# A change to a kernel

A Trainium2 kernel in raw Bass. Each change is traced through the code before it is run; then its result is given, and at the end why.

## The inputs

From the reference program:

~~~python
kernel_name = 'mk_gnn_ffn_d1_gnn_r8_1d964c'
~~~

The reference program's inputs, by name, type and shape:

~~~text
x: float32 [1250, 768]
src: int32 [20000]
dst: int32 [20000]
edge_type_4: int32 [20000]
L0_gnn_W1: float32 [4, 768, 768]
L0_gnn_root1: float32 [768, 768]
L0_gnn_b1: float32 [768]
L0_gnn_W2: float32 [4, 768, 768]
L0_gnn_root2: float32 [768, 768]
L0_gnn_b2: float32 [768]
L0_gnn_W3: float32 [4, 768, 768]
L0_gnn_root3: float32 [768, 768]
L0_gnn_b3: float32 [768]
L0_ffn_enc_w: float32 [768, 64]
L0_ffn_enc_b: float32 [64]
L0_ffn_sw_w: float32 [64, 8]
L0_ffn_sw_b: float32 [8]
L0_ffn_w1: float32 [8, 768, 64]
L0_ffn_b1: float32 [8, 64]
L0_ffn_w2: float32 [8, 64, 768]
L0_ffn_b2: float32 [8, 768]
~~~

## The kernel

This version passes the check below. Parts that the changes do not touch are left out, as marked.

~~~python
import concourse.bass as bass
from concourse import mybir
from contextlib import ExitStack
NODES = 1250
D = 768
EDGES = 20000
RELS = 4
LAYERS = 3
EXPERTS = 8
RANK = 64
ROWS = 125
TILES = NODES // ROWS
# ... lines 13 to 24 stand in the diff
T_TILES = 2 * TILES
XS = 16.0
WS = 1024.0
EPS = 1e-5
def gnn_ffn(nc, x, src, dst, etype, conv_w, conv_b, enc_w, enc_b, sw_w, sw_b, w1, b1, w2, b2, out):
    fp32, fp16, i32 = mybir.dt.float32, mybir.dt.float16, mybir.dt.int32
    ALU = mybir.AluOpType
    ACT = mybir.ActivationFunctionType
    AX = mybir.AxisListType
    ds = bass.ds
    ctx = ExitStack()
    with ctx:
        ctx.enter_context(nc.allow_non_contiguous_dma(reason="small constant loads"))
        def sb(name, shape, dt):
            return ctx.enter_context(nc.sbuf_tensor(name, shape, dt))
# ... lines 40 to 46 stand in the diff
        w_stage = sb("w_stage", [128, 2, KD, HALF], fp32)
        w_sb = sb("w_sb", [128, 2, 2, KD, HALF], fp16)
# ... lines 49 to 67 stand in the diff
        enc_bs = sb("enc_bs", [128, 1], fp32)
        sw_ws = sb("sw_ws", [128, EXPERTS], fp32)
# ... lines 70 to 76 stand in the diff
        exps = sb("exps", [128, 2, EXPERTS], fp32)
        route = sb("route", [128, 5, 2], fp32)
# ... lines 79 to 82 left out
        edge_room = xT[:, 0, :, :, :].rearrange("p k t n -> p (k t n)").bitcast(fp32)
        PE_ = 2 * CHUNK
# ... lines 85 to 100 stand in the diff
        w1_f = stage_flat[:, 0:KD * HID].rearrange("p (k n) -> p k n", k=KD)
        enc_f = stage_flat[:, KD * HID:KD * (HID + RANK)].rearrange("p (k n) -> p k n", k=KD)
        w_flat = w_sb[:, :, :, :, :].rearrange("p a b k n -> p (a b k n)")
        w1s = w_flat[:, 0:2 * KD * HID].rearrange("p (b k n) -> p b k n", b=2, k=KD)
        at = 2 * KD * HID
# ... lines 106 to 110 left out
        TOK = 256
        hid = free[:, 0:2 * KH * TOK].rearrange("p (b k n) -> p b k n", b=2, k=KH)
        at = 2 * KH * TOK
# ... lines 114 to 116 left out
        at += 2 * KH * TOK
        x_enc = free[0:RANK, at:at + 2 * TOK].bitcast(fp32)
# ... lines 119 to 139 stand in the diff
        w_ready = [sem("w_ready_0"), sem("w_ready_1")]
        bias_loaded = sem("bias_loaded")
        bias_scaled = sem("bias_scaled")
        ln_step = sem("ln_step")
        ln_root = sem("ln_root")
        staged = sem("staged")
        x_done = sem("x_done")
        h_high = sem("h_high")
        x_free = sem("x_free")
# ... lines 149 to 172 left out
        gated_high = sem("gated_high")
        hid_ready = sem("hid_ready")
# ... lines 175 to 181 stand in the diff
            for i, a in enumerate((src, dst, etype)):
                sp.dma_start(edge_i[:, i, :], a.rearrange("(p n) -> p n", p=PAIRS)).then_inc(edges_loaded, 16)
            x_tiles = x.rearrange("(t p) d -> p t d", p=ROWS)
            sp.dma_start(acc[0:ROWS, :, :], x_tiles).then_inc(x_loaded, 16)
            def load_w(layer, m, half):
                mat = conv_w[ds(layer, 1), m, :, half * HALF:(half + 1) * HALF]
                sp.dma_start(w_stage[:, half, :, :],
                             mat.rearrange("a (k p) n -> p (a k) n", p=128)).then_inc(w_loaded[half], 16)
# ... lines 190 to 196 stand in the diff
            for j in range(2):
# ... lines 198 to 215 stand in the diff
            def load_counts(layer, r):
                sp.wait_ge(g_done, (layer * RELS + r - 1) * 2 * TILES)
                sp.dma_start(counts[:, r % 2, :], counts_dram[r]).then_inc(counts_loaded[r % 2], 16)
# ... lines 219 to 256 left out
            with sp.Fori(1, TILES // 2) as tp:
                for j in range(2):
                    sp.wait_ge(residual, 2 * tp + j - 1)
                    load_x_again(2 * tp + j, j)
            with sp.Fori(0, TILES) as t:
                sp.wait_ge(out_added, 2 + 2 * t + 2)
# ... lines 263 to 318 stand in the diff
                for k in range(KD // 2):
                    tr = pe.transpose(t_bank[parity][:, k * 128:k * 128 + ROWS],
                                      stage[0:ROWS, j, k * 128:(k + 1) * 128], ident[0:ROWS, 0:ROWS])
                tr.then_inc(t_done, 1)
            def transpose_normalised(first, turn):
                with pe.Fori(0, TILES) as t:
# ... lines 325 to 354 stand in the diff
                    pe.wait_ge(w_ready[half], layer * MATS + u // 2 + 1)
                    if u == 0:
                        pe.wait_ge(t_free, 2 + (layer + 1) * T_TILES)
                    for j in range(2):
# ... lines 359 to 377 stand in the diff
                mm.then_inc(g_done, 1)
            def wait_product_g(layer, r, half):
                pe.wait_ge(x_free, 2 + layer * X_TILES + (2 * r + half + 3) * TILES)
# ... lines 381 to 387 left out
            def product_g_last(layer, half):
# ... lines 389 to 397 left out
                        turn(t - 1, 1 - parity)
                counts_tile(layer, r, half, TILES - 1, 1)
# ... lines 400 to 406 stand in the diff
                        product_g(layer, r, half)
                        product_x(layer, 2 * r + 4 + half)
                for half in range(2):
                    if last:
# ... lines 411 to 423 stand in the diff
                for k in range(KD):
                    for a, b in ((0, 0), (1, 0), (0, 1)):
                        mm = pe.matmul(bank_ap, weights[:, a, k, cols], tokens(b, k, c),
# ... lines 427 to 476 left out
            with pe.Fori(1, TILES // 2) as c:
                tokens_front(c, False)
# ... lines 479 to 486 stand in the diff
            dve.sem_inc(out_added, 2)
            for s in range(2):
                dve.sem_inc(counts_loaded[s], 16)
            dve.wait_ge(edges_loaded, 48)
            dve.scalar_tensor_tensor(key_f, edge_i[:, 1, :], float(RELS), edge_i[:, 2, :],
# ... lines 492 to 537 stand in the diff
                tile = acc[R, ds(t, 1), :].rearrange("p a (b n) -> p (a b) n", b=2)
# ... lines 539 to 572 left out
            def normalise(first):
                with dve.Fori(0, TILES) as t:
                    for j in range(2):
                        dve.tensor_scalar(stage[R, j, :],
                                          acc[R, ds(t, 1), j * HALF:(j + 1) * HALF].rearrange("p a n -> p (a n)"),
                                          mean_var[R, ds(t, 1), 0], rstd[R, 3, ds(t, 1)],
                                          ALU.subtract, ALU.mult).then_inc(staged, 1)
# ... lines 580 to 583 left out
                statistics(t)
# ... lines 585 to 605 stand in the diff
                dve.scalar_tensor_tensor(w_sb[:, half, 1, :, :], w_stage[:, half, :, :], WS,
                                         w_sb[:, half, 0, :, :], ALU.mult, ALU.subtract)\
# ... lines 608 to 625 stand in the diff
                    for j in range(2):
# ... lines 627 to 629 left out
                        dve.scalar_tensor_tensor(lo_, x_bank[j][R, 0:HALF], DOWN, hi,
                                                 ALU.mult, ALU.subtract).then_inc(x_free, 1)
            def add_messages(layer, r, half, t, parity, target):
# ... lines 633 to 638 stand in the diff
                cols = slice(half * HALF, (half + 1) * HALF)
                tile = acc[R, ds(t, 1), cols].rearrange("p a n -> p (a n)")
                dve.scalar_tensor_tensor(tile if target is None else target, g_bank[parity][R, 0:HALF],
                                         inv_deg[R, ds(t, 1), r], tile,
                                         ALU.mult, ALU.add).then_inc(g_free, 1)
# ... lines 644 to 647 left out
            def add_last_relation(layer, half):
                r = RELS - 1
                def add(t, parity):
# ... lines 651 to 658 left out
                add(TILES - 1, 1)
# ... lines 660 to 670 stand in the diff
                for r in range(RELS - 1):
# ... lines 672 to 677 left out
                for half in range(2):
                    if last:
# ... lines 680 to 690 stand in the diff
            dve.wait_ge(ffn_high, 1)
# ... lines 692 to 718 left out
            def token_routes(c):
# ... lines 720 to 731 left out
                for j in range(2):
                    ins = dve.scalar_tensor_tensor(rank[R, j, :], logits[R, j, :], route[R, largest, j:j + 1],
# ... lines 734 to 773 left out
        def _(act):
            R = slice(0, ROWS)
            def high_of_tile(half, t, parity, count, func):
                act.wait_ge(t_done, count + 1)
                ks = slice(half * KD // 2, (half + 1) * KD // 2)
# ... lines 779 to 787 left out
            def root(first):
# ... lines 789 to 811 stand in the diff
                act.activation(w_sb[:, half, 0, :, :], w_stage[:, half, :, :], ACT.Copy, scale=WS)\
                   .then_inc(w_high, 1)
            def high_of_next_weights(layer, u):
                act.wait_ge(x_done, layer * X_TILES + (u + 1) * TILES)
# ... lines 816 to 822 stand in the diff
                    for j in range(2):
                        t = 2 * tp + j
                        act.wait_ge(x_done, layer * X_TILES + u * TILES + t + 1)
                        act.activation(h[R, half, 0, ds(t, 1), :].rearrange("p a n -> p (a n)"),
                                       x_bank[j][R, 0:HALF], ACT.Copy, scale=1.0 / WS).then_inc(h_high, 1)
            def high_of_last_relation(layer, half):
                with act.Fori(0, TILES // 2) as tp:
                    for j in range(2):
                        high_of_tile(half, 2 * tp + j, j, (layer + 1) * T_TILES + half * TILES + 2 * tp + j, ACT.Relu)
# ... lines 832 to 837 stand in the diff
                if not last:
# ... lines 839 to 875 left out
def kernel(x, src, dst, edge_type_4, L0_gnn_W1, L0_gnn_root1, L0_gnn_b1, L0_gnn_W2, L0_gnn_root2, L0_gnn_b2,
# ... lines 877 to 883 left out
                        ((L0_gnn_root1, L0_gnn_W1), (L0_gnn_root2, L0_gnn_W2), (L0_gnn_root3, L0_gnn_W3))])
# ... lines 885 to 891 stand in the diff
        arrays[f"in_{name}"] = a
# ... lines 893 to 897 left out
~~~

## The check

Each version is built for the chip and then run in the instruction-level simulator with its race detector on. The run must end, and the outputs must be finite and agree with the reference within bounds. A version can fail by a data race, a semaphore race, a deadlock, NaN or inf, wrong values, a read of memory that it has not written, or a refusal by the build. The simulator fills memory that was never written with NaN and refuses most reads of bytes that still belong to an earlier tile. The race detector takes semaphore waits and drains, with what follows from them, as order. Queue order serves between TensorE's matmuls and transposes, except in the row-tile case below; on another engine it does not order a compute instruction's write after an earlier compute instruction's read, whatever the distance. It also counts as data races, when nothing orders them, two engines on one PSUM bank and 32-partition quadrant, reads included; two matmuls from different row tiles of one tiling mode into one bank and quadrant; and two Pool instructions in which different Q7 cores both read or both write the same 16 partitions, the cores being counted from each operand's start partition. A wait on an engine's compute instruction covers its earlier compute instructions. Most reads of SBUF or PSUM bytes last written under another tensor's name are refused, padding included.

## Change 1, to the kernel above

~~~diff
--- before.py
+++ after.py
@@ -13,12 +13,17 @@
 KD = D // 128
 HALF = D // 2
 PAIRS = 80
-CHUNK = EDGES // (2 * PAIRS)
-GROUP_DST = 25
+CHUNKS = 2 * PAIRS
+CHUNK = EDGES // CHUNKS
+GROUP_DST = 32
 GROUP = GROUP_DST * RELS
-GROUPS = NODES // GROUP_DST
-SRC_COLS = NODES + 4
-CNT = TILES * NODES + 4
+GROUPS = -(-NODES // GROUP_DST)
+COUNTED = GROUPS + 1
+SRC_PART = 418
+SRC_COLS = 3 * SRC_PART
+DSTS = GROUPS * GROUP_DST
+CNT = TILES * DSTS
+HOTS = 3
 MATS = RELS + 1
 X_TILES = 2 * MATS * TILES
 G_TILES = 2 * RELS * TILES
@@ -40,7 +45,7 @@
         def sem(name):
             return ctx.enter_context(nc.semaphore(name))
         counts_dram = nc.dram_tensor("counts_scratch", (RELS, 128, CNT), fp16, kind="Internal").ap()
-        deg_dram = nc.dram_tensor("deg_scratch", (NODES * RELS,), fp32, kind="Internal").ap()
+        inv_dram = nc.dram_tensor("inv_deg_scratch", (DSTS * RELS,), fp32, kind="Internal").ap()
         counts = sb("counts", [128, RELS, CNT], fp16)
         xT = sb("xT", [128, 2, KD, TILES, 128], fp16)
         acc = sb("acc", [128, TILES, D], fp32)
@@ -49,19 +54,26 @@
         bias = sb("bias", [128, D], fp32)
         stage = sb("stage", [128, 2, HALF], fp32)
         ident = sb("ident", [128, 128], fp32)
-        key_t = sb("key_t", [128, 2, PAIRS], fp32)
-        src_t = sb("src_t", [128, 2, PAIRS], fp32)
+        ident16 = sb("ident16", [128, 128], fp16)
+        key_t = sb("key_t", [128, CHUNKS], fp32)
+        src_t = sb("src_t", [128, CHUNKS], fp32)
+        hot_src = sb("hot_src", [128, HOTS, SRC_COLS], fp16)
+        hot_key = sb("hot_key", [128, HOTS, GROUP], fp16)
+        iota_src = sb("iota_src", [128, SRC_COLS], fp16)
+        iota_key = sb("iota_key", [128, GROUP], fp16)
+        zeros = sb("zeros", [128, 128], fp16)
+        group_counts = sb("group_counts", [128, 2, SRC_COLS], fp16)
+        deg_k = sb("deg_k", [128, COUNTED], fp32)
         inv_deg = sb("inv_deg", [128, TILES, RELS], fp32)
-        group_lo = sb("group_lo", [128, GROUPS], fp32)
-        pair_up = sb("pair_up", [128, 1], fp32)
-        pair_down = sb("pair_down", [128, 1], fp32)
-        key_min = sb("key_min", [128, 1], fp32)
-        key_max = sb("key_max", [128, 1], fp32)
-        meets = sb("meets", [128, 4, GROUPS], fp32)
-        before = sb("before", [128, GROUPS + 1], fp32)
+        group_lo = sb("group_lo", [128, COUNTED], fp32)
+        chunk_up = sb("chunk_up", [128, 2], fp32)
+        chunk_down = sb("chunk_down", [128, 2], fp32)
+        key_min = sb("key_min", [128, 2], fp32)
+        key_max = sb("key_max", [128, 2], fp32)
+        before = sb("before", [128, COUNTED + 1], fp32)
         ends = sb("ends", [128, 4], fp32)
-        starts = sb("starts", [1, 2, GROUPS + 1], fp32)
-        table = sb("table", [1, 2, GROUPS + 1], i32)
+        starts = sb("starts", [1, 2, COUNTED + 1], fp32)
+        table = sb("table", [1, 2, COUNTED + 1], i32)
         stats = sb("stats", [128, TILES, 2, 6], fp32)
         mean_var = sb("mean_var", [128, TILES, 2], fp32)
         rstd = sb("rstd", [128, 4, TILES], fp32)
@@ -70,7 +82,6 @@
         sw_bs = sb("sw_bs", [128, 2, EXPERTS], fp32)
         b1s = sb("b1s", [128, EXPERTS // 2], fp32)
         descending = sb("descending", [128, EXPERTS], fp32)
-        pick = sb("pick", [EXPERTS, EXPERTS // 2, 128], fp32)
         logits = sb("logits", [128, 2, EXPERTS], fp32)
         rank = sb("rank", [128, 2, EXPERTS], fp32)
         gate = sb("gate", [128, 2, EXPERTS], fp32)
@@ -85,16 +96,13 @@
         edge_i = edge_room[0:PAIRS, 0:3 * PE_].bitcast(i32).rearrange("p (a n) -> p a n", a=3)
         key_f = edge_room[0:PAIRS, 3 * PE_:4 * PE_]
         src_f = edge_room[0:PAIRS, 4 * PE_:5 * PE_]
-        hot_room = w_stage[:, 1, :, :].rearrange("p k n -> p (k n)").bitcast(fp16)
-        hot_src = [hot_room[:, i * SRC_COLS:(i + 1) * SRC_COLS] for i in range(2)]
-        iota_src = hot_room[:, 2 * SRC_COLS:3 * SRC_COLS]
-        at = 3 * SRC_COLS
-        hot_key = [hot_room[:, at + i * GROUP:at + (i + 1) * GROUP] for i in range(2)]
-        iota_key = hot_room[:, at + 2 * GROUP:at + 3 * GROUP]
-        ones = hot_room[:, at + 3 * GROUP:at + 3 * GROUP + 128]
-        zeros = hot_room[:, at + 3 * GROUP + 128:at + 3 * GROUP + 256]
-        assert at + 3 * GROUP + 256 <= 2 * KD * HALF
-        deg_row = acc[0:1, :, :].rearrange("p t n -> p (t n)")[:, 0:NODES * RELS]
+        at = 5 * PE_
+        above, meets = (edge_room[0:PAIRS, at + 2 * i * COUNTED:at + 2 * (i + 1) * COUNTED]
+                        .rearrange("p (c g) -> p c g", c=2) for i in range(2))
+        at += 4 * COUNTED
+        reach = edge_room[0:PAIRS, at:at + 4 * COUNTED].rearrange("p (i c g) -> p i c g", i=2, c=2)
+        deg_g = hot_src[0:GROUPS, 0, 0:2 * GROUP].bitcast(fp32)
+        pick = group_counts[0:EXPERTS, 0, 0:EXPERTS * 128].bitcast(fp32).rearrange("e (k n) -> e k n", n=128)
         stage_flat = w_stage[:, :, :, :].rearrange("p a k n -> p (a k n)")
         HID = EXPERTS * RANK
         KH = HID // 128
@@ -119,21 +127,27 @@
         at += 2 * TOK
         gate_t = free[0:EXPERTS, at:at + 2 * TOK].bitcast(fp32)
         assert at + 2 * TOK <= H_N
-        bank = [ctx.enter_context(nc.psum_tensor(f"bank{i}", [128, 512], fp32)) for i in range(8)]
+        psum = ctx.enter_context(nc.psum_tensor("psum", [128, 8 * 512], fp32))
+        bank = [psum[:, i * 512:(i + 1) * 512] for i in range(8)]
         x_bank, g_bank, t_bank = bank[0:2], bank[2:4], bank[6:8]
         edges_loaded = sem("edges_loaded")
         x_loaded = sem("x_loaded")
         consts_made = sem("consts_made")
+        pick_made = sem("pick_made")
         prep = sem("prep")
         prep_pe = sem("prep_pe")
-        hot_ready = [sem("hot_ready_a"), sem("hot_ready_b")]
-        hot_used = [sem("hot_used_a"), sem("hot_used_b")]
+        hot_ready = sem("hot_ready")
+        hot_used = sem("hot_used")
         group_counted = sem("group_counted")
         group_copied = sem("group_copied")
+        slab_turned = sem("slab_turned")
+        slab_copied = sem("slab_copied")
+        rooms_stored = sem("rooms_stored")
         counts_stored = sem("counts_stored")
-        deg_stored = sem("deg_stored")
-        deg_loaded = sem("deg_loaded")
-        inv_made = sem("inv_made")
+        inv_step = sem("inv_step")
+        inv_turned = sem("inv_turned")
+        inv_stored = sem("inv_stored")
+        inv_loaded = sem("inv_loaded")
         counts_loaded = [sem("counts_loaded_0"), sem("counts_loaded_1")]
         w_loaded = [sem("w_loaded_0"), sem("w_loaded_1")]
         w_high = sem("w_high")
@@ -175,7 +189,7 @@
         out_done = sem("out_done")
         out_added = sem("out_added")
         out_stored = sem("out_stored")
-        CONSTS = 13
+        CONSTS = 15
         block = ctx.enter_context(nc.Block())
         @block.sync
         def _(sp):
@@ -190,7 +204,8 @@
             def load_bias(layer):
                 sp.dma_start(bias[0:ROWS, :], conv_b[ds(layer, 1), :].to_broadcast([ROWS, D]))\
                   .then_inc(bias_loaded, 16)
-            load_w(0, 0, 0)
+            for half in range(2):
+                load_w(0, 0, half)
             load_bias(0)
             sp.dma_start(enc_bs[0:RANK, :], enc_b.rearrange("(p a) -> p a", a=1)).then_inc(ffn_small, 16)
             sp.dma_start(sw_ws[0:RANK, :], sw_w).then_inc(ffn_small, 16)
@@ -198,18 +213,21 @@
                 sp.dma_start(sw_bs[0:ROWS, j, :], sw_b.rearrange("(a e) -> a e", a=1).to_broadcast([ROWS, EXPERTS]))\
                   .then_inc(ffn_small, 16)
             sp.dma_start(b1s[:, :], b1.rearrange("(k a) r -> (a r) k", a=2)).then_inc(ffn_small, 16)
-            sp.wait_ge(group_copied, 2 + GROUPS)
-            load_w(0, 0, 1)
-            sp.dma_start(deg_dram.rearrange("(a n) -> a n", a=1), deg_row).then_inc(deg_stored, 16)
-            for r in (2, 3, 0, 1):
-                sp.dma_start(counts_dram[r], counts[:, r, :]).then_inc(counts_stored, 16)
-            sp.wait_ge(deg_stored, 16)
-            sp.dma_start(inv_deg[0:ROWS, :, :], deg_dram.rearrange("(t p r) -> p t r", p=ROWS, r=RELS))\
-              .then_inc(deg_loaded, 16)
             for half in range(2):
                 sp.wait_ge(w_ready[half], 1)
                 load_w(0, 1, half)
-            sp.wait_ge(counts_stored, 16 * RELS)
+            sp.wait_ge(slab_copied, 1 + 2 * GROUPS)
+            for r in (2, 3):
+                sp.dma_start(counts_dram[r], counts[:, r, :]).then_inc(rooms_stored, 16)
+            sp.wait_ge(inv_step, 3)
+            sp.dma_start(inv_dram.rearrange("(g k) -> g k", g=GROUPS), deg_g).then_inc(inv_stored, 16)
+            for r in (0, 1):
+                sp.dma_start(counts_dram[r], counts[:, r, :]).then_inc(counts_stored, 16)
+            sp.wait_ge(inv_stored, 16)
+            sp.dma_start(inv_deg[0:ROWS, :, :],
+                         inv_dram[0:NODES * RELS].rearrange("(t p r) -> p t r", p=ROWS, r=RELS)).then_inc(inv_loaded, 16)
+            sp.wait_ge(rooms_stored, 32)
+            sp.wait_ge(counts_stored, 32)
             def next_w(layer, m, half):
                 sp.wait_ge(w_ready[half], layer * MATS + m)
                 load_w(layer, m, half)
@@ -263,56 +281,60 @@
                 sp.dma_start(out[ds(t * ROWS, ROWS), :], acc[0:ROWS, ds(t, 1), :].rearrange("p a n -> p (a n)"))\
                   .then_inc(out_stored, 16)
             sp.wait_ge(out_stored, 16 * TILES)
-            sp.wait_ge(deg_loaded, 16)
         @block.gpsimd
         def _(pool):
             pool.memset(ident[:, :], 0.0).then_inc(consts_made, 1)
             pool.memset(before[:, :], 1.0).then_inc(consts_made, 1)
-            pool.memset(pick[:, :, :], 1.0).then_inc(consts_made, 1)
-            pool.wait_ge(consts_made, 3)
-            pool.affine_select(out=ident[:, :], in_=ident[:, :], compare_op=ALU.not_equal, fill=1.0,
-                               base=0, pattern=[[-1, 128]], channel_multiplier=1).then_inc(consts_made, 1)
+            pool.memset(ident16[:, :], 0.0).then_inc(consts_made, 1)
+            pool.memset(zeros[:, :], 0.0).then_inc(consts_made, 1)
+            pool.wait_ge(consts_made, 4)
+            for m in (ident, ident16):
+                pool.affine_select(out=m[:, :], in_=m[:, :], compare_op=ALU.not_equal, fill=1.0,
+                                   base=0, pattern=[[-1, 128]], channel_multiplier=1).then_inc(consts_made, 1)
             pool.affine_select(out=before[:, :], in_=before[:, :], compare_op=ALU.is_gt, fill=0.0,
-                               base=0, pattern=[[1, GROUPS + 1]], channel_multiplier=-1).then_inc(consts_made, 1)
-            pick4 = pick[:, :, :].rearrange("e k (a r) -> e k a r", a=2)
-            pool.affine_select(out=pick4, in_=pick4, compare_op=ALU.is_equal, fill=0.0, base=0,
-                               pattern=[[-2, KH], [-1, 2], [0, RANK]], channel_multiplier=1)\
-                .then_inc(consts_made, 1)
-            pool.iota(group_lo[:, :], [[GROUP, GROUPS]], base=0, channel_multiplier=0,
+                               base=0, pattern=[[1, COUNTED + 1]], channel_multiplier=-1).then_inc(consts_made, 1)
+            pool.iota(group_lo[:, :], [[GROUP, COUNTED]], base=0, channel_multiplier=0,
                       allow_small_or_imprecise_dtypes=True).then_inc(consts_made, 1)
-            pool.iota(pair_up[:, :], [[0, 1]], base=1, channel_multiplier=1,
+            pool.iota(chunk_up[:, :], [[1, 2]], base=1, channel_multiplier=2,
                       allow_small_or_imprecise_dtypes=True).then_inc(consts_made, 1)
-            pool.iota(pair_down[:, :], [[0, 1]], base=PAIRS, channel_multiplier=-1,
+            pool.iota(chunk_down[:, :], [[-1, 2]], base=CHUNKS, channel_multiplier=-2,
                       allow_small_or_imprecise_dtypes=True).then_inc(consts_made, 1)
             pool.iota(descending[:, :], [[-1, EXPERTS]], base=EXPERTS, channel_multiplier=0,
                       allow_small_or_imprecise_dtypes=True).then_inc(consts_made, 1)
-            pool.iota(iota_src, [[1, SRC_COLS]], base=0, channel_multiplier=0,
+            pool.iota(iota_src[:, :], [[1, SRC_COLS]], base=0, channel_multiplier=0,
                       allow_small_or_imprecise_dtypes=True).then_inc(consts_made, 1)
-            pool.iota(iota_key, [[1, GROUP]], base=0, channel_multiplier=0,
+            pool.iota(iota_key[:, :], [[1, GROUP]], base=0, channel_multiplier=0,
                       allow_small_or_imprecise_dtypes=True).then_inc(consts_made, 1)
-            pool.memset(ones, 1.0)
-            pool.memset(zeros, 0.0)
-            pool.memset(counts[:, :, TILES * NODES:CNT], 0.0)
             pool.wait_ge(prep_pe, 3)
             for part in range(2):
-                pool.memset(xT[:, part, :, :, ROWS:128], 0.0)
-            pool.drain().then_inc(consts_made, 1)
+                pool.memset(xT[:, part, :, :, ROWS:128], 0.0).then_inc(consts_made, 1)
+            pool.wait_ge(slab_copied, 1 + 2 * GROUPS)
+            pool.wait_ge(group_copied, 2 + COUNTED)
+            pool.memset(pick, 1.0).then_inc(pick_made, 1)
+            pool.wait_ge(pick_made, 1)
+            pick4 = pick.rearrange("e k (a r) -> e k a r", a=2)
+            pool.affine_select(out=pick4, in_=pick4, compare_op=ALU.is_equal, fill=0.0, base=0,
+                               pattern=[[-2, KH], [-1, 2], [0, RANK]], channel_multiplier=1)\
+                .then_inc(pick_made, 1)
         @block.tensor
         def _(pe):
-            pe.wait_ge(consts_made, 12)
+            pe.wait_ge(consts_made, CONSTS - 2)
             pe.wait_ge(prep, 2)
             for i, table_f in enumerate((key_f, src_f)):
                 for c in range(2):
                     tr = pe.transpose(bank[6][0:CHUNK, (2 * i + c) * PAIRS:(2 * i + c + 1) * PAIRS],
                                       table_f[:, c * CHUNK:(c + 1) * CHUNK], ident[0:PAIRS, 0:PAIRS])
             tr.then_inc(prep_pe, 1)
-            pe.wait_ge(prep, 7)
-            pe.transpose(bank[7][0:GROUPS, 0:PAIRS], meets[0:PAIRS, 2, :], ident[0:PAIRS, 0:PAIRS])
-            pe.transpose(bank[7][0:GROUPS, PAIRS:2 * PAIRS], meets[0:PAIRS, 3, :], ident[0:PAIRS, 0:PAIRS])\
-              .then_inc(prep_pe, 1)
-            pe.wait_ge(prep, 14)
-            pe.matmul(bank[5][0:1, 0:GROUPS + 1], ends[0:GROUPS, 2:3], before[0:GROUPS, :], start=True, stop=True)
-            pe.matmul(bank[5][0:1, 64:64 + GROUPS], ends[0:GROUPS, 1:2], ident[0:GROUPS, 0:GROUPS],
+            pe.wait_ge(prep, 12)
+            for i in range(2):
+                for c in range(2):
+                    o = (2 * i + c) * PAIRS
+                    tr = pe.transpose(bank[7][0:COUNTED, o:o + PAIRS], reach[0:PAIRS, i, c, :],
+                                      ident[0:PAIRS, 0:PAIRS])
+            tr.then_inc(prep_pe, 1)
+            pe.wait_ge(prep, 20)
+            pe.matmul(bank[5][0:1, 0:COUNTED + 1], ends[0:COUNTED, 2:3], before[0:COUNTED, :], start=True, stop=True)
+            pe.matmul(bank[5][0:1, 64:64 + COUNTED], ends[0:COUNTED, 1:2], ident[0:COUNTED, 0:COUNTED],
                       start=True, stop=True).then_inc(prep_pe, 1)
             def transpose_tile(j, parity, count):
                 pe.wait_ge(t_free, count + 1)
@@ -325,30 +347,62 @@
                     for j in range(2):
                         pe.wait_ge(staged, turn * T_TILES + 2 * t + j + 1)
                         transpose_tile(j, j, first + 2 * t + j)
-            pe.wait_ge(prep, 18)
+            pe.wait_ge(prep, 21)
             transpose_normalised(0, 0)
             pe.wait_ge(consts_made, CONSTS)
-            with pe.Fori(0, GROUPS // 2) as gp:
-                for j in range(2):
-                    g = 2 * gp + j
-                    left, right, deg = bank[3 * j], bank[3 * j + 1], bank[3 * j + 2]
-                    pe.wait_ge(group_copied, g + 1)
-                    for b in (left, right, deg):
-                        pe.matmul(b[:, 0:1], zeros, zeros[:, 0:1], start=True, stop=False, skip_group_check=True)
-                    first = pe.value_load(table[0:1, 0, ds(g, 1)], min_val=1, max_val=GROUPS * PAIRS)
-                    last = pe.value_load(table[0:1, 0, ds(g + 1, 1)], min_val=2, max_val=GROUPS * PAIRS + 1)
-                    with pe.Fori(first, last) as step:
-                        for c in range(2):
-                            pe.wait_ge(hot_ready[c], step)
-                            for s in range(TILES):
-                                b = left if s < TILES // 2 else right
-                                o = s % (TILES // 2) * GROUP
-                                pe.matmul(b[:, o:o + GROUP], hot_src[c][0:CHUNK, s * ROWS:s * ROWS + 128],
-                                          hot_key[c][0:CHUNK, :], start=False, stop=False, skip_group_check=True)
-                            pe.matmul(deg[:, 0:GROUP], ones[0:CHUNK, :], hot_key[c][0:CHUNK, :],
-                                      start=False, stop=False, skip_group_check=True).then_inc(hot_used[c], 1)
-                    pe.matmul(deg[:, 0:1], zeros, zeros[:, 0:1], start=False, stop=True,
-                              skip_group_check=True).then_inc(group_counted, 1)
+            pe.wait_ge(prep, 24)
+            X_PARTS = ((0, 1), (2,), (3, 4), (5,))
+            def count_group(g, parity):
+                banks = bank[3 * parity:3 * parity + 3]
+                pe.wait_ge(group_copied, g + 1)
+                for b in banks:
+                    pe.matmul(b[:, 0:1], zeros[:, :], zeros[:, 0:1], start=True, stop=False, skip_group_check=True)
+                first = pe.value_load(table[0:1, 0, ds(g, 1)], min_val=1, max_val=COUNTED * CHUNKS)
+                last = pe.value_load(table[0:1, 0, ds(g + 1, 1)], min_val=2, max_val=COUNTED * CHUNKS + 1)
+                with pe.Fori(first, last) as step:
+                    pe.wait_ge(hot_ready, step)
+                    keys = hot_key[0:CHUNK, ds(step % HOTS, 1), :].rearrange("p a n -> p (a n)")
+                    for i, b in enumerate(banks):
+                        srcs = hot_src[0:CHUNK, ds(step % HOTS, 1), i * SRC_PART:(i + 1) * SRC_PART]
+                        mm = pe.matmul(b[:, 0:SRC_PART], keys, srcs.rearrange("p a n -> p (a n)"),
+                                       start=False, stop=False, skip_group_check=True)
+                    mm.then_inc(hot_used, 1)
+                for b in banks:
+                    mm = pe.matmul(b[:, 0:1], zeros[:, :], zeros[:, 0:1], start=False, stop=True,
+                                   skip_group_check=True)
+                mm.then_inc(group_counted, 1)
+            def turn_slab(g, parity, part):
+                if part == 0:
+                    pe.wait_ge(group_copied, 2 + g + 1)
+                pe.wait_ge(slab_copied, 2 * g + part + 1)
+                slab = bank[6].bitcast(fp16)
+                for i in range(TILES // 2):
+                    s = part * (TILES // 2) + i
+                    tr = pe.transpose(slab[:, i * 128:(i + 1) * 128],
+                                      group_counts[:, parity, s * ROWS:s * ROWS + 128], ident16[:, :])
+                tr.then_inc(slab_turned, 1)
+            def x_tile_part(bank_ap, layer, half, t, ks):
+                for k in ks:
+                    for a, b in ((0, 0), (0, 1), (1, 0)):
+                        mm = pe.matmul(bank_ap, xT[:, a, k, ds(t, 1), :].rearrange("p a n -> p (a n)"),
+                                       w_sb[:, half, b, k, :], start=(k == 0 and a == 0 and b == 0),
+                                       stop=(k == KD - 1 and a == 1))
+                return mm
+            count_group(0, 0)
+            with pe.Fori(0, GROUPS // 4) as q:
+                for i in range(4):
+                    g = 4 * q + i
+                    count_group(g + 1, (i + 1) % 2)
+                    turn_slab(g, i % 2, 0)
+                    if i == 0:
+                        pe.wait_ge(w_ready[0], 1)
+                        pe.wait_ge(x_free, 2 + q)
+                    mm = x_tile_part(bank[7][:, 0:HALF], 0, 0, q, X_PARTS[i])
+                    if i == 3:
+                        mm.then_inc(x_done, 1)
+                    turn_slab(g, i % 2, 1)
+            pe.wait_ge(inv_step, 2)
+            pe.transpose(bank[7][0:GROUPS, 0:GROUP], deg_k[:, 0:GROUPS], ident[:, :]).then_inc(inv_turned, 1)
             def product_x(layer, u):
                 half = u % 2
                 with pe.Fori(0, TILES // 2) as tp:
@@ -359,19 +413,12 @@
                         t = 2 * tp + j
                         n = layer * X_TILES + u * TILES + t
                         pe.wait_ge(x_free, n + 1)
-                        for k in range(KD):
-                            for a, b in ((0, 0), (0, 1), (1, 0)):
-                                mm = pe.matmul(x_bank[j][:, 0:HALF],
-                                               xT[:, a, k, ds(t, 1), :].rearrange("p a n -> p (a n)"),
-                                               w_sb[:, half, b, k, :],
-                                               start=(k == 0 and a == 0 and b == 0),
-                                               stop=(k == KD - 1 and a == 1))
-                        mm.then_inc(x_done, 1)
+                        x_tile_part(x_bank[j][:, 0:HALF], layer, half, t, range(KD)).then_inc(x_done, 1)
             def counts_tile(layer, r, half, t, parity):
                 n = layer * G_TILES + (2 * r + half) * TILES + t
                 pe.wait_ge(g_free, n + 1)
                 for s in range(TILES):
-                    lhs = counts[0:ROWS, r % 2, ds(s * NODES + t * ROWS, 128)]
+                    lhs = counts[0:ROWS, r % 2, ds(s * DSTS + t * ROWS, 128)]
                     for b in range(2):
                         mm = pe.matmul(g_bank[parity][:, 0:HALF], lhs, h[0:ROWS, half, b, s, :],
                                        start=(s == 0 and b == 0), stop=(s == TILES - 1 and b == 1))
@@ -400,7 +447,7 @@
                 turn(TILES - 2, 0)
                 turn(TILES - 1, 1)
             def layer_products(layer, last):
-                for u in range(4):
+                for u in range(1, 4):
                     product_x(layer, u)
                 for r in range(RELS - 1):
                     for half in range(2):
@@ -411,13 +458,16 @@
                         product_g(layer, RELS - 1, half)
                     else:
                         product_g_last(layer, half)
-            pe.wait_ge(group_copied, 2 + GROUPS)
+                if not last:
+                    product_x(layer + 1, 0)
+            pe.wait_ge(group_copied, 2 + COUNTED)
             with pe.Fori(0, LAYERS - 1) as layer:
                 layer_products(layer, False)
             layer_products(LAYERS - 1, True)
             transpose_normalised(LAYERS * T_TILES, 1)
             pe.wait_ge(ffn_ready, 3)
             pe.wait_ge(ffn_small, 80)
+            pe.wait_ge(pick_made, 2)
             def tokens(part, k, c):
                 return xT[:, part, k, ds(2 * c, 2), :].rearrange("p a n -> p (a n)")
             def three(bank_ap, weights, cols, c):
@@ -479,8 +529,7 @@
             outputs(TILES // 2 - 1)
         @block.vector
         def _(dve):
-            for c in range(2):
-                dve.sem_inc(hot_used[c], 1)
+            dve.sem_inc(hot_used, HOTS)
             dve.sem_inc(x_free, 2)
             dve.sem_inc(g_free, 2)
             dve.sem_inc(t_free, 2)
@@ -492,46 +541,50 @@
                                      ALU.mult, ALU.add).then_inc(prep, 1)
             dve.tensor_copy(src_f, edge_i[:, 0, :]).then_inc(prep, 1)
             dve.wait_ge(prep, 1)
-            dve.tensor_reduce(key_min[0:PAIRS, :], key_f, AX.X, ALU.min).then_inc(prep, 1)
-            dve.tensor_reduce(key_max[0:PAIRS, :], key_f, AX.X, ALU.max).then_inc(prep, 1)
+            by_chunk = key_f.rearrange("p (c n) -> p c n", c=2)
+            dve.tensor_reduce(key_min[0:PAIRS, :], by_chunk, AX.X, ALU.min).then_inc(prep, 1)
+            dve.tensor_reduce(key_max[0:PAIRS, :], by_chunk, AX.X, ALU.max).then_inc(prep, 1)
             dve.wait_ge(prep, 4)
-            dve.wait_ge(consts_made, 12)
+            dve.wait_ge(consts_made, CONSTS - 2)
             lo = group_lo[0:PAIRS, :]
-            dve.tensor_scalar(meets[0:PAIRS, 0, :], lo, float(GROUP - 1), key_min[0:PAIRS, :],
-                              ALU.add, ALU.is_ge).then_inc(prep, 1)
-            dve.wait_ge(prep, 5)
-            dve.scalar_tensor_tensor(meets[0:PAIRS, 1, :], lo, key_max[0:PAIRS, :], meets[0:PAIRS, 0, :],
-                                     ALU.is_le, ALU.mult).then_inc(prep, 1)
+            P = slice(0, PAIRS)
+            for c in range(2):
+                dve.tensor_scalar(above[P, c, :], lo, float(GROUP - 1), key_min[P, c:c + 1],
+                                  ALU.add, ALU.is_ge).then_inc(prep, 1)
             dve.wait_ge(prep, 6)
-            dve.tensor_scalar(meets[0:PAIRS, 2, :], meets[0:PAIRS, 1, :], pair_up[0:PAIRS, :], None, ALU.mult)
-            dve.tensor_scalar(meets[0:PAIRS, 3, :], meets[0:PAIRS, 1, :], pair_down[0:PAIRS, :], None,
-                              ALU.mult).then_inc(prep, 1)
+            for c in range(2):
+                dve.scalar_tensor_tensor(meets[P, c, :], lo, key_max[P, c:c + 1], above[P, c, :],
+                                         ALU.is_le, ALU.mult).then_inc(prep, 1)
+            dve.wait_ge(prep, 8)
+            for i, value in enumerate((chunk_up, chunk_down)):
+                for c in range(2):
+                    dve.tensor_scalar(reach[P, i, c, :], meets[P, c, :], value[P, c:c + 1], None,
+                                      ALU.mult).then_inc(prep, 1)
             dve.wait_ge(prep_pe, 1)
-            dve.tensor_copy(key_t[0:CHUNK, :, :], bank[6][0:CHUNK, 0:2 * PAIRS].rearrange("p (c n) -> p c n", c=2))\
-               .then_inc(prep, 1)
-            dve.tensor_copy(src_t[0:CHUNK, :, :],
-                            bank[6][0:CHUNK, 2 * PAIRS:4 * PAIRS].rearrange("p (c n) -> p c n", c=2))\
-               .then_inc(prep, 1)
+            for i, t_sb in enumerate((key_t, src_t)):
+                dve.tensor_copy(t_sb[0:CHUNK, :].rearrange("p (n c) -> p c n", c=2),
+                                bank[6][0:CHUNK, 2 * i * PAIRS:2 * (i + 1) * PAIRS].rearrange("p (c n) -> p c n", c=2))\
+                   .then_inc(prep, 1)
             dve.wait_ge(prep_pe, 2)
-            G = slice(0, GROUPS)
-            dve.tensor_reduce(ends[G, 0:2], bank[7][G, 0:2 * PAIRS].rearrange("p (a n) -> p a n", a=2),
+            G = slice(0, COUNTED)
+            dve.tensor_reduce(ends[G, 0:2], bank[7][G, 0:4 * PAIRS].rearrange("p (a n) -> p a n", a=2),
                               AX.X, ALU.max).then_inc(prep, 1)
-            dve.wait_ge(prep, 10)
+            dve.wait_ge(prep, 15)
             dve.tensor_scalar(ends[G, 0:1], ends[G, 0:1], 1.0, None, ALU.max).then_inc(prep, 1)
-            dve.tensor_scalar(ends[G, 1:2], ends[G, 1:2], -1.0, float(PAIRS), ALU.mult, ALU.add).then_inc(prep, 1)
-            dve.wait_ge(prep, 12)
+            dve.tensor_scalar(ends[G, 1:2], ends[G, 1:2], -1.0, float(CHUNKS), ALU.mult, ALU.add).then_inc(prep, 1)
+            dve.wait_ge(prep, 17)
             dve.tensor_scalar(ends[G, 3:4], ends[G, 0:1], -1.0, None, ALU.add).then_inc(prep, 1)
-            dve.wait_ge(prep, 13)
-            dve.tensor_tensor(ends[G, 1:2], ends[G, 1:2], ends[G, 3:4], ALU.min)
-            dve.drain()
+            dve.wait_ge(prep, 18)
+            dve.tensor_tensor(ends[G, 1:2], ends[G, 1:2], ends[G, 3:4], ALU.min).then_inc(prep, 1)
+            dve.wait_ge(prep, 19)
             dve.tensor_tensor(ends[G, 2:3], ends[G, 0:1], ends[G, 1:2], ALU.subtract).then_inc(prep, 1)
             dve.wait_ge(prep_pe, 3)
-            dve.tensor_scalar(starts[:, 0, :], bank[5][0:1, 0:GROUPS + 1], 1.0, None, ALU.add).then_inc(prep, 1)
-            dve.wait_ge(prep, 15)
-            dve.tensor_tensor(starts[:, 1, G], bank[5][0:1, 64:64 + GROUPS], starts[:, 0, G],
+            dve.tensor_scalar(starts[:, 0, :], bank[5][0:1, 0:COUNTED + 1], 1.0, None, ALU.add).then_inc(prep, 1)
+            dve.wait_ge(prep, 21)
+            dve.tensor_tensor(starts[:, 1, G], bank[5][0:1, 64:64 + COUNTED], starts[:, 0, G],
                               ALU.subtract).then_inc(prep, 1)
             dve.tensor_copy(table[:, 0, :], starts[:, 0, :]).then_inc(prep, 1)
-            dve.wait_ge(prep, 16)
+            dve.wait_ge(prep, 22)
             dve.tensor_copy(table[:, 1, G], starts[:, 1, G]).then_inc(prep, 1)
             R = slice(0, ROWS)
             def statistics(t):
@@ -585,21 +638,6 @@
             aggregate(0)
             reciprocal_root(0, 1)
             normalise(0)
-            dve.wait_ge(consts_made, CONSTS)
-            with dve.Fori(0, GROUPS) as g:
-                first = dve.value_load(table[0:1, 0, ds(g, 1)], min_val=1, max_val=GROUPS * PAIRS)
-                last = dve.value_load(table[0:1, 0, ds(g + 1, 1)], min_val=2, max_val=GROUPS * PAIRS + 1)
-                shift = dve.value_load(table[0:1, 1, ds(g, 1)], min_val=-GROUPS * PAIRS, max_val=PAIRS)
-                with dve.Fori(first, last) as step:
-                    pair = dve.snap(step + shift).with_bounds(min_val=0, max_val=PAIRS - 1)
-                    for c in range(2):
-                        dve.wait_ge(hot_used[c], step)
-                        dve.tensor_scalar(hot_key[c][0:CHUNK, :], iota_key[0:CHUNK, :],
-                                          group_lo[0:CHUNK, ds(g, 1)], key_t[0:CHUNK, c, ds(pair, 1)],
-                                          ALU.add, ALU.is_equal)
-                        dve.tensor_scalar(hot_src[c][0:CHUNK, :], iota_src[0:CHUNK, :],
-                                          src_t[0:CHUNK, c, ds(pair, 1)], None,
-                                          ALU.is_equal).then_inc(hot_ready[c], 1)
             def low_of_weights(layer, u):
                 half = u % 2
                 dve.wait_ge(w_high, layer * 2 * MATS + u + 1)
@@ -608,18 +646,54 @@
                    .then_inc(w_ready[half], 1)
             low_of_weights(0, 0)
             low_of_weights(0, 1)
-            dve.wait_ge(deg_stored, 16)
             DOWN = 1.0 / WS
+            def scale_bias(layer):
+                dve.wait_ge(bias_loaded, 16 * (layer + 1))
+                dve.tensor_scalar(bias[R, :], bias[R, :], XS, None, ALU.mult).then_inc(bias_scaled, 1)
+            def bias_tile(layer, half, t, x_bank_):
+                dve.wait_ge(x_done, layer * X_TILES + half * TILES + t + 1)
+                cols = slice(half * HALF, (half + 1) * HALF)
+                dve.scalar_tensor_tensor(acc[R, ds(t, 1), cols].rearrange("p a n -> p (a n)"),
+                                         x_bank_[R, 0:HALF], DOWN, bias[R, cols],
+                                         ALU.mult, ALU.add).then_inc(x_free, 1)
             def add_bias(layer, half):
                 with dve.Fori(0, TILES // 2) as tp:
                     dve.wait_ge(bias_scaled, layer + 1)
                     for j in range(2):
-                        t = 2 * tp + j
-                        dve.wait_ge(x_done, layer * X_TILES + half * TILES + t + 1)
-                        cols = slice(half * HALF, (half + 1) * HALF)
-                        dve.scalar_tensor_tensor(acc[R, ds(t, 1), cols].rearrange("p a n -> p (a n)"),
-                                                 x_bank[j][R, 0:HALF], DOWN, bias[R, cols],
-                                                 ALU.mult, ALU.add).then_inc(x_free, 1)
+                        bias_tile(layer, half, 2 * tp + j, x_bank[j])
+            scale_bias(0)
+            dve.wait_ge(bias_scaled, 1)
+            def hot_rows(g):
+                first = dve.value_load(table[0:1, 0, ds(g, 1)], min_val=1, max_val=COUNTED * CHUNKS)
+                last = dve.value_load(table[0:1, 0, ds(g + 1, 1)], min_val=2, max_val=COUNTED * CHUNKS + 1)
+                shift = dve.value_load(table[0:1, 1, ds(g, 1)], min_val=-COUNTED * CHUNKS, max_val=CHUNKS)
+                with dve.Fori(first, last) as step:
+                    chunk = dve.snap(step + shift).with_bounds(min_val=0, max_val=CHUNKS - 1)
+                    dve.wait_ge(hot_used, step)
+                    dve.tensor_scalar(hot_key[0:CHUNK, ds(step % HOTS, 1), :].rearrange("p a n -> p (a n)"),
+                                      iota_key[0:CHUNK, :], group_lo[0:CHUNK, ds(g, 1)],
+                                      key_t[0:CHUNK, ds(chunk, 1)], ALU.add, ALU.is_equal)
+                    dve.tensor_scalar(hot_src[0:CHUNK, ds(step % HOTS, 1), :].rearrange("p a n -> p (a n)"),
+                                      iota_src[0:CHUNK, :], src_t[0:CHUNK, ds(chunk, 1)], None,
+                                      ALU.is_equal).then_inc(hot_ready, 1)
+            def hot_groups(q, first):
+                for i in range(4):
+                    hot_rows(4 * q + i + 1)
+                    if i == 0 and not first:
+                        bias_tile(0, 0, q - 1, bank[7])
+            dve.wait_ge(consts_made, CONSTS)
+            dve.wait_ge(prep, 24)
+            hot_rows(0)
+            hot_groups(0, True)
+            with dve.Fori(1, GROUPS // 4) as q:
+                hot_groups(q, False)
+            bias_tile(0, 0, TILES - 1, bank[7])
+            dve.wait_ge(group_copied, 2 + COUNTED)
+            dve.tensor_scalar(deg_k[:, :], deg_k[:, :], 1.0, None, ALU.max).then_inc(inv_step, 1)
+            dve.wait_ge(inv_step, 1)
+            dve.reciprocal(deg_k[:, :], deg_k[:, :]).then_inc(inv_step, 1)
+            dve.wait_ge(inv_turned, 1)
+            dve.tensor_copy(deg_g, bank[7][0:GROUPS, 0:GROUP]).then_inc(inv_step, 1)
             def low_of_hidden(layer, u):
                 half = u % 2
                 with dve.Fori(0, TILES // 2) as tp:
@@ -633,6 +707,7 @@
                 n = layer * G_TILES + (2 * r + half) * TILES + t
                 dve.wait_ge(g_done, n + 1)
                 if isinstance(r, int) and r == 0:
+                    dve.wait_ge(inv_loaded, 16)
                     dve.wait_ge(x_free, 2 + layer * X_TILES + (half + 1) * TILES)
                 else:
                     dve.wait_ge(g_free, 2 + n - 2 * TILES + 1)
@@ -660,11 +735,9 @@
                 turn(TILES - 2, 0)
                 turn(TILES - 1, 1)
             def layer_work(layer, last):
-                dve.wait_ge(bias_loaded, 16 * (layer + 1))
-                dve.tensor_scalar(bias[R, :], bias[R, :], XS, None, ALU.mult).then_inc(bias_scaled, 1)
-                for u in range(2):
-                    add_bias(layer, u)
-                    low_of_weights(layer, u + 2)
+                low_of_weights(layer, 2)
+                add_bias(layer, 1)
+                low_of_weights(layer, 3)
                 for u in range(2, 4):
                     low_of_hidden(layer, u)
                     low_of_weights(layer, u + 2)
@@ -680,11 +753,9 @@
                         add_relation(layer, RELS - 1, half)
                     else:
                         add_last_relation(layer, half)
-            dve.wait_ge(deg_loaded, 16)
-            dve.tensor_scalar(inv_deg[R, :, :], inv_deg[R, :, :], 1.0, None, ALU.max).then_inc(inv_made, 1)
-            dve.wait_ge(inv_made, 1)
-            dve.reciprocal(inv_deg[R, :, :], inv_deg[R, :, :]).then_inc(inv_made, 1)
-            dve.wait_ge(inv_made, 2)
+                if not last:
+                    scale_bias(layer + 1)
+                    add_bias(layer + 1, 0)
             with dve.Fori(0, LAYERS - 1) as layer:
                 layer_work(layer, False)
             layer_work(LAYERS - 1, True)
@@ -789,23 +860,11 @@
                 act.wait_ge(ln_step, first + PER_TILE * TILES + 1)
                 act.activation(rstd[R, 1, :], rstd[R, 0, :], ACT.Sqrt).then_inc(ln_root, 1)
             act.sem_inc(group_copied, 2)
+            act.sem_inc(slab_copied, 1)
             root(0)
             act.wait_ge(prep_pe, 3)
             act.wait_ge(consts_made, CONSTS)
             high_of_normalised(0)
-            by_relation = counts[:, :, 0:TILES * NODES].rearrange("p r (s n) -> p s r n", s=TILES)
-            act.wait_ge(staged, T_TILES)
-            with act.Fori(0, GROUPS // 2) as gp:
-                for j in range(2):
-                    g = 2 * gp + j
-                    act.wait_ge(group_counted, g + 1)
-                    for b in range(2):
-                        ss = slice(b * TILES // 2, (b + 1) * TILES // 2)
-                        act.activation(by_relation[:, ss, :, ds(g * GROUP_DST, GROUP_DST)],
-                                       bank[3 * j + b][:, 0:GROUP * TILES // 2]
-                                       .rearrange("p (s d r) -> p s r d", d=GROUP_DST, r=RELS), ACT.Copy)
-                    act.activation(deg_row[:, ds(g * GROUP, GROUP)], bank[3 * j + 2][0:1, 0:GROUP], ACT.Copy)\
-                       .then_inc(group_copied, 1)
             def high_of_weights(layer, u):
                 half = u % 2
                 act.wait_ge(w_loaded[half], 16 * (layer * MATS + u // 2 + 1))
@@ -816,7 +875,27 @@
                 high_of_weights(layer, u + 2)
             high_of_weights(0, 0)
             high_of_weights(0, 1)
-            act.wait_ge(counts_stored, 16 * RELS)
+            by_relation = counts[:, :, :].rearrange("p r (s n) -> p s r n", s=TILES)
+            def copy_group(g, parity):
+                act.wait_ge(group_counted, g + 1)
+                act.activation(group_counts[:, parity, :].rearrange("p (b n) -> p b n", b=3),
+                               psum[:, 3 * parity * 512:3 * (parity + 1) * 512]
+                               .rearrange("p (b n) -> p b n", b=3)[:, :, 0:SRC_PART],
+                               ACT.Copy, accum_out=deg_k[:, ds(g, 1)]).then_inc(group_copied, 1)
+            def copy_slab(g, part):
+                act.wait_ge(slab_turned, 2 * g + part + 1)
+                ss = slice(part * TILES // 2, (part + 1) * TILES // 2)
+                act.activation(by_relation[:, ss, :, ds(g * GROUP_DST, GROUP_DST)],
+                               bank[6].bitcast(fp16)[:, 0:GROUP * TILES // 2]
+                               .rearrange("p (s d r) -> p s r d", d=GROUP_DST, r=RELS),
+                               ACT.Copy).then_inc(slab_copied, 1)
+            copy_group(0, 0)
+            with act.Fori(0, GROUPS // 4) as q:
+                for i in range(4):
+                    g = 4 * q + i
+                    copy_slab(g, 0)
+                    copy_slab(g, 1)
+                    copy_group(g + 1, (i + 1) % 2)
             def high_of_hidden(layer, u):
                 half = u % 2
                 with act.Fori(0, TILES // 2) as tp:
@@ -832,6 +911,7 @@
             def layer_work(layer, last):
                 for u in range(2 * MATS):
                     if u >= 2:
+                        act.wait_ge(rooms_stored, 32)
                         high_of_hidden(layer, u)
                     if u + 2 < 2 * MATS or not last:
                         high_of_next_weights(layer, u)
@@ -885,7 +965,7 @@
     conv_b = _np.stack([_np.asarray(b) for b in (L0_gnn_b1, L0_gnn_b2, L0_gnn_b3)])
     given = [x, src, dst, edge_type_4, conv_w, conv_b, L0_ffn_enc_w, L0_ffn_enc_b, L0_ffn_sw_w, L0_ffn_sw_b,
              L0_ffn_w1, L0_ffn_b1, L0_ffn_w2, L0_ffn_b2]
-    nc = _bacc.Bacc("TRN2", target_bir_lowering=False, num_devices=1)
+    nc = _bacc.Bacc("TRN2", target_bir_lowering=False, num_devices=1, dynamic_dma_scratch_size=1024)
     arrays, args = {}, []
     for name, a in zip(_INS, given):
         a = _np.ascontiguousarray(a)
~~~

### Trace

1. The diff in order.
- Constants: 32 destinations per group, GROUP 128, GROUPS 40, COUNTED 41, SRC_PART 418, SRC_COLS 1254, DSTS 1280, CNT 12800, HOTS 3.
- Buffers: new `hot_src`, `hot_key`, `iota_*`, `zeros`, `ident16`, `group_counts`, `deg_k`; `above`/`meets`/`reach` sit in `edge_room`; `deg_g` is a view of `hot_src`, `pick` of `group_counts`; PSUM becomes one tensor.
- Semaphores: `hot_ready`, `hot_used`, `slab_*`, `rooms_stored`, `inv_*`, `pick_made`; CONSTS 15.
- SP: both first weight halves load early; new store order.
- Pool: new constants; late `pick`.
- PE: three-bank counting, fp16 slab transposes, x product of layer 0 half 0 in bank 7, rotated layer loop.
- DVE: per-chunk prep, hot ring, early `bias_tile`, reciprocals.
- ACT: `copy_group`, `copy_slab`, `rooms_stored` wait.
- Build: DMA scratch 1024.

2. Space in bytes per partition. counts 102400, xT 30720, acc 30720, w_stage and w_sb 18432 each, bias and stage 3072 each: 206848. ident 512, ident16 256, key_t and src_t 1280: 208896. hot_src 7524, hot_key 768, iota_src 2508, iota_key 256, zeros 256, group_counts 5016: 225224. The printed small tensors add about 2540: near 227764. With 224 KiB less 1024 the limit is about 228,200. Rounding each to 32 bytes adds about 364, giving 228128. Lines 79 to 82 are not shown; the printed total fits narrowly. No printed Pool line issues a DMA.

3. Pool constants: four memsets, three selects (7), then `group_lo`, `chunk_up`, `chunk_down`, `descending`, `iota_src`, `iota_key` reach 13 = CONSTS - 2; two xT memsets make 15. The xT memsets wait for `prep_pe` 3, whose PE producers need only 13. No cycle. iota values to 1253 are exact in fp16.

4. prep by hand: 2 tables, 4 min/max, 6 above, 8 meets, 12 reach, 14 key_t/src_t, 15 reduce, 17, 18, 19, 20 lengths, 21 starts, 22, 23, 24 tables. The PE waits 12, 20, 21, 24 and DVE waits 6, 8, 15, 17, 18, 19, 21, 22 name the right producers. `edge_room` has 3840 fp32; the last index is 1578. xT is overwritten only after `prep_pe` 3, by which time `reach` has been transposed.

5. Chunk order: `"p (n c) -> p c n"` gives chunk 2*pair+c; `chunk_up` is 1+2p+c, `chunk_down` 160-2p-c. Bank 7 columns 0:160 and 160:320 match the a=2 reduction. Could group 40 (keys from 5120, the largest key being 4999) run no step? ends0 becomes 1, ends1 min(160, 0) = 0, so length 1 on chunk 0 with no match. Every bank column is therefore written.

6. Hot ring. `hot_used` starts at 3; step 1 waits 1, step 4 waits 4, so step 1 was consumed before slot 1 is rewritten; a middle step 100 waits 100, meaning 97 consumed. `hot_ready` sits on the second DVE write, and the wait covers `hot_key`. Matmul: K 125, M 128, N 418, inside one bank. The zeros matmul clears the bank's bits, so later columns overwrite first and then add, as the Trainium skill's PSUM page describes.

7. Group ring. count_group(0) waits 1, (1) waits 2, (2) waits 3 = copy 0 done, (40) waits 41 = copy 38 done. Could copy_group(g+1) overwrite counts still being turned? It follows copy_slab(g,1), which waits slab_turned 2g+2; the same parity was last read by turn_slab(g-1). Ordered. turn_slab(0,0) needs slab_copied 1 (initial), (0,1) needs 2, (39,1) needs 80. Bank 6 thus alternates PE and ACT without overlap.

8. Slab shape: five fp16 transposes of 128 columns, 1280 bytes, one bank, even contiguous runs. Input end 1125+128 = 1253 is within 1254. The destination takes five tiles, four relations, 32 destinations; g=39 ends at 1280. All CNT bytes are written on all 128 partitions, so the removed tail memset leaves no hole. `counts_tile` ends at s*1280+1253.

9. Does the early x product read unfinished xT? It no longer waits on `t_free`. turn_slab before it waits for copy_group on ACT, after high_of_normalised; `w_ready[0]` comes from DVE after normalise. The ACT and DVE writers are both covered, and Pool's memsets of the padding by PE's wait for `consts_made` CONSTS. Bank 7's earlier transposes are covered the same way.

10. Early x ring. Tile q waits x_free 2+q, which needs bias_tile(q-1). DVE reaches that after hot_rows(4q+1), and PE has already done count_group(4q+1). bias_tile waits x_done q, posted at the previous i=3. First trip needs 2 (initial); last tile 9 is taken after the loop. No deadlock. Bank 7's group is opened at k=0 and closed at k=5, with no other write into that bank between.

11. bias_tile writes acc, which DVE read in normalise. DVE queue order would not suffice; x_done follows PE transposes that waited `staged` 20, which orders it.

12. Degrees: deg_k column g is the sum over 1254 sources, four never matching. DVE waits group_copied 43 = 2+41. Transpose waits inv_step 2, after bias_tile(9) read bank 7. deg_g overwrites hot_src after inv_turned, so all PE reads are over. Address g*128+k equals dst*4+rel, and the reload takes the first 5000. DVE waits inv_loaded before the first relation.

13. Stores: slab_copied 81 = 1+80 precedes them all. ACT waits rooms_stored 32 before writing h; DVE's low half comes through h_high, though its wait is in a part left out. Rooms 0 and 1 are reloaded only after counts_stored 32. w_stage matrix 1 waits w_ready 1, issued before counting ends.

14. `pick` waits slab_copied 81 and group_copied 43, so parity 0 is idle; fill and select are separated by pick_made 1, and PE waits 2. Same tensor name, 8 partitions, 512 fp32: in bounds.

15. Rotated layers: PE and DVE run x product 0 and add_bias 0 of the next layer at the end of the current one. The instruction sequence is the old one with the loop edge moved. Before product_x(0,1), PE waits group_copied 43, freeing banks 0 to 5.

16. No fault was found. The riskiest new access is the early x product's read of xT and use of bank 7; `pe.wait_ge(w_ready[0], 1)` with the group_copied wait closes it. Remaining doubt lies in the tight SBUF total and the register-valued `step % HOTS`. A pass is expected.

Verdict before the run: it passes the check (chance of passing: 80 in 100).

### Result

The version passed the check.

## Why change 1 passed

A near version failed with a data race:

~~~text
RaceCondition: Single-core race (core 0)
WRITE(group_counts) without proper synchronization with prior op WRITE(group_counts) which is Activation instruction #144, but this WRITE is only synchronized with Activation instructions through #143.
Prior Instruction I-11812 : ACT Activation out=[dt.float16@group_counts_set:[[2508, 128], [1, 1254]], dt.float32@deg_k_set:R[Activation_tmp_11810][[41, 128], [1, 1]]] in=[dt.float32@psum_set:[[4096, 128], [512, 3], [1, 418]], 0, 1, 0] func=ActivationFunctionType.Copy  update:S[group_copied]++1
[cut]
~~~

From that version to this one:

~~~diff
--- before.py
+++ after.py
@@ -310,4 +310,5 @@
                 pool.memset(xT[:, part, :, :, ROWS:128], 0.0).then_inc(consts_made, 1)
             pool.wait_ge(slab_copied, 1 + 2 * GROUPS)
+            pool.wait_ge(group_copied, 2 + COUNTED)
             pool.memset(pick, 1.0).then_inc(pick_made, 1)
             pool.wait_ge(pick_made, 1)
~~~

The easiest break is the late reuse of `group_counts` for `pick`, which is `group_counts[0:EXPERTS, 0, ...]`, so slot 0. On ACT the last trip (g = 39) runs `copy_slab(g, 0)`, `copy_slab(g, 1)`, then `copy_group(g + 1, (i + 1) % 2)`: group 40, i = 3, slot 0. The slab copies bring `slab_copied` to 1 + 80 = 81, exactly what Pool's first wait asks, one ACT instruction before group 40's copy writes slot 0. That copy brings `group_copied` to 2 + 41 = 43, so Pool's order after it comes only from `pool.wait_ge(group_copied, 2 + COUNTED)`, ahead of `pool.memset(pick, 1.0)`.

The near version lacks only that line. Its message names a `WRITE(group_counts)` against the Activation instruction with `accum_out` in `deg_k` and `group_copied` ++1, #144, with order reaching only #143. #144 is a `copy_group`. The excerpt does not name the later write, but apart from the ACT copies only the `pick` memset and select write `group_counts`, and the one differing line stands before that memset. The wait for `slab_copied` 81 reaches exactly the last slab copy, so #143 is that copy and #144, the next ACT instruction, is group 40's.

The deciding rule, from the check and shown by the message: a wait on an engine's compute instruction covers that instruction and the engine's earlier compute instructions, never a later one.

The trace in hindsight. Step 14 decided it: it asks for both 81 and 43 before calling slot 0 idle, though it does not say that the last `copy_group` follows the last slab copy, and step 16 names the early x product as the riskiest access instead.

Step 4 is false where it says "the last index is 1578": 1250 + 164 + 164 = 1578 is the end, so the last index is 1577, still inside 3840.

Step 2's sum of 227764 recounts; its rounding to 228128 is a guess and lines 79 to 82 are left out, as step 2 notes. Step 13 leans on a left-out DVE wait.

The pass settles the space total and `step % HOTS` as far as build and simulator go; the chip is not run.

To carry over. When a buffer of a finished ring is reused under another view, find the last instructions that write or read that slot and check that waits or drains cover them, because a semaphore value posted by the instruction just before one of them on the same engine does not cover it.
